# A change to a kernel

A Trainium2 kernel in raw Bass. Each change is traced through the code before it is run; then its result is given, and at the end why.

## The inputs

From the reference program:

~~~python
kernel_name = 'mk_conv_seq_d2_conv_nchw128_r2_251faa'
~~~

The reference program's inputs, by name, type and shape:

~~~text
x: float32 [8, 64, 64, 64]
L0_conv_k_td: float32 [9, 64, 64]
L0_conv_k_dt: float32 [9, 64, 64]
L0_conv_k_lr: float32 [9, 64, 64]
L0_conv_k_rl: float32 [9, 64, 64]
L1_conv_w_fc1: float32 [16, 64]
L1_conv_ln1_w: float32 [16]
L1_conv_ln1_b: float32 [16]
L1_conv_w_fc2: float32 [1600, 16]
L1_conv_ln2_w: float32 [64]
L1_conv_ln2_b: float32 [64]
L1_conv_w_expand: float32 [256, 64]
L1_conv_w_shrink: float32 [64, 256]
L1_conv_grn_gamma: float32 [256]
L1_conv_grn_beta: float32 [256]
~~~

## The kernel

This version passes the check below. Parts that the changes do not touch are left out, as marked.

~~~python
import math
from contextlib import ExitStack
import concourse.bass as bass
from concourse import mybir
F32 = mybir.dt.float32
F32R = mybir.dt.float32r
BF16 = mybir.dt.bfloat16
ALU = mybir.AluOpType
ACT = mybir.ActivationFunctionType
AX = mybir.AxisListType
P = 128
B, C, H, W = 8, 64, 64, 64
TAPS = 9
REACH = 2
OFFSETS = 2 * REACH + 1
WP, HP = W // 2, H // 2
PADDED = WP + 2 * REACH
LINE = B * WP
UNROLL = 12
ROWS_A_LOAD = 4
SLOTS = 4
# ... lines 22 to 26 left out
CR, CE = C // 4, 4 * C
HALVES = CE // P
EPS = 1e-6
T_GROUP = P // CR
T_GROUPS = -(-K * K // T_GROUP)
UNITS = 2 * B
ROWS = HP // 2
UCOLS = ROWS * W
CROWS = ROWS // 2
COLS = CROWS * W
SUBS = 2
STAT_COLS = UCOLS // 4 // SUBS
XW, XJ = W + K - 1, HP + 2
PE_TAPS = [(1, s) for s in range(K)]
DVE_TAPS = [("cross", 0), ("cross", 1), ("cross", 3), ("cross", 4), ("up", 0), ("up", 4), ("down", 0), ("down", 4),
# ... lines 42 to 44 left out
ACT_TAPS = [MIDDLE + SIDES, MIDDLE[::-1] + SIDES]
def build(nc, x, k_td, k_dt, k_lr, k_rl, fc1, ln1_w, ln1_b, fc2, ln2_w, ln2_b,
          expand, shrink, gamma, beta, out):
    with ExitStack() as ctx:
        ctx.enter_context(nc.allow_non_contiguous_dma(reason="small parameters and rows of images"))
        psum = ctx.enter_context(nc.psum_tensor("psum", [P, 8, 512], F32))
        bank = [psum[:, i, :] for i in range(8)]
        def sb(name, shape, dt=F32):
            return ctx.enter_context(nc.sbuf_tensor(name, shape, dt))
        kept = dict(
            x=sb("x", [P, B, HP, W]),
            ident=sb("ident", [P, P]),
# ... lines 57 to 60 left out
            mean_ce=sb("mean_ce", [P, 1]),
            fc1_t=sb("fc1_t", [P, CR]),
# ... lines 63 to 74 left out
def scans(nc, bank, kept, x, kernels, fc1, ln1_w, ln1_b, fc2, ln2_w, ln2_b,
          expand, shrink, gamma, beta):
    ident = kept["ident"]
# ... lines 78 to 80 left out
    with ExitStack() as ctx:
        def sb(name, shape, dt=F32):
            return ctx.enter_context(nc.sbuf_tensor(name, shape, dt))
        def sem(name):
            return ctx.enter_context(nc.semaphore(name))
# ... lines 86 to 122 left out
        first = [sum(counts[:s]) for s in range(4)]
# ... lines 124 to 147 left out
        def _(sp):
# ... lines 149 to 173 left out
            sp.dma_start(fc1_in[:, 1, :], fc1).then_inc(params, 16)
            for h in range(2):
                sp.dma_start(fc2_in[C * h:C * h + C, :],
                             fc2.rearrange("(c t) r -> c (t r)", t=K * K)).then_inc(params, 16)
                sp.dma_start(expand_in[:, :, h, :],
                             expand.rearrange("(m o) c -> o m c", m=HALVES)).then_inc(params, 16)
# ... lines 180 to 183 left out
            sp.dma_start(shrink_in[:, :], shrink).then_inc(params, 16)
            sp.dma_start(kept["gamma"][:, :], gamma.rearrange("(m o) -> o m", m=HALVES)).then_inc(params, 16)
            sp.dma_start(kept["beta"][:, :], beta.rearrange("(m o) -> o m", m=HALVES)).then_inc(params, 16)
            for i, v in enumerate((ln1_w, ln1_b)):
                sp.dma_start(kept["ln1_wb"][:, i, :],
                             v.rearrange("(a r) -> a r", a=1).to_broadcast([B, CR])).then_inc(params, 16)
            for n in range(STAGES, LOADS):
                sp.wait_ge(x_spread, 4 * (n - STAGES + 1))
                load(n)
        @block.gpsimd
        def _(pool):
            pool.memset(ident[:, :], 0.0).then_inc(ident_zero, 1)
# ... lines 196 to 204 left out
            pool.affine_select(out=own, in_=own, compare_op=ALU.is_ge, fill=0.0, base=0,
                               pattern=[[-CR, T_GROUP]], channel_multiplier=1).then_inc(mask_step, 1)
            pool.wait_ge(mask_step, 2)
            pool.affine_select(out=own, in_=own, compare_op=ALU.is_ge, fill=0.0, base=CR - 1,
                               pattern=[[CR, T_GROUP]], channel_multiplier=-1).then_inc(mask_step, 1)
# ... lines 210 to 216 left out
            def add_line(n, last_line):
                pool.wait_ge(line_done, n)
                pool.wait_ge(summed, n - first[3])
                pool.tensor_tensor(line_sum, line_sum, last_line, ALU.add).then_inc(summed, 1)
# ... lines 221 to 227 left out
            pool.wait_ge(line_done, first[3])
# ... lines 229 to 232 left out
        def _(act):
            def spread(i, n, part):
                g, p, v = part // 2, part % 2, n % STAGES
                load = STAGES * i + n
                rows = (by_w[:, :, ROWS_A_LOAD * load:ROWS_A_LOAD * (load + 1), :] if isinstance(i, int) else
# ... lines 238 to 245 left out
            def turn(r, j, hp, count):
                if count is not None:
                    act.wait_ge(line_done, count)
                for p in range(2):
                    o = by_h[C * hp:C * hp + C, :, :, :].rearrange("c b (i p) j -> c b i p j", p=2)
                    if isinstance(j, int):
                        dst = o[:, :, :, p, j]
                    else:
                        dst = o[:, :, :, p, bass.ds(j, 1)].rearrange("c b i a -> c b (i a)")
                    src = (by_w[C * p:C * p + C, :, r, :] if isinstance(r, int) else
                           by_w[C * p:C * p + C, :, bass.ds(r, 1), :].rearrange("c b a i -> c b (a i)"))
                    act.activation(dst, src, ACT.Copy).then_inc(turned, 1)
# ... lines 258 to 292 left out
            act.wait_ge(line_done, first[3])
            act.activation(kept_line(3, W - 1), line(3, W - 1), ACT.Copy)
        @block.vector
        def _(dve):
            dve.memset(taps[0:C, :, 0, 1, :], 0.0)
            dve.memset(taps[C:P, :, OFFSETS - 1, 0, :], 0.0).then_inc(taps_zero, 1)
            for t in (line_hi, line_lo):
                dve.memset(t[:, 0, :, :].bitcast(F32), 0.0)
                for i0 in (0, REACH + WP):
                    last = dve.memset(t[:, 1:SLOTS, :, i0:i0 + REACH].bitcast(F32), 0.0)
            last.then_inc(line_zero, 1)
# ... lines 304 to 325 left out
            part = slice(REACH, REACH + WP)
            as_lines = lambda t: t.rearrange("p (b i) -> p b i", b=B)
            def keep_line(s, k, slot):
                made = (slot + 1) % SLOTS
                dve.wait_ge(low_ready, first[s] + k + 1)
                dve.tensor_tensor(kept_line(s, row_of(s, k)), line_hi[:, made, :, part].bitcast(F32),
                                  line_lo[:, made, :, part].bitcast(F32), ALU.add).then_inc(line_done, 1)
            def high(s, k, slot):
# ... lines 334 to 339 left out
                dve.scalar_tensor_tensor(out=line_hi[:, (slot + 1) % SLOTS, :, part],
                                         in0=as_lines(line_ps[slot][:, 0:LINE]), scalar=0.0,
                                         in1=x_line, op0=ALU.max, op1=ALU.add).then_inc(high_ready, 1)
            def low(s, k, slot):
# ... lines 344 to 346 left out
                dve.scalar_tensor_tensor(out=line_lo[:, (slot + 1) % SLOTS, :, part],
                                         in0=as_lines(line_ps[slot][:, 0:LINE]), scalar=0.0,
                                         in1=as_lines(rest[:, slot % 2, :]), op0=ALU.max,
                                         op1=ALU.add).then_inc(low_ready, 1)
# ... lines 351 to 373 left out
            dve.wait_ge(line_done, first[2])
# ... lines 375 to 380 left out
        def _(pe):
            def main_product(s, k, slot):
# ... lines 383 to 385 left out
                for d in range(OFFSETS):
                    mm = pe.matmul(line_ps[slot][:, 0:LINE], taps_hi[:, s, d, :],
                                   line_hi[:, slot, :, d:d + WP], start=(d == 0), stop=(d == OFFSETS - 1))
                mm.then_inc(main_done, 1)
            def low_products(s, k, slot):
# ... lines 391 to 397 left out
                for d in range(OFFSETS):
                    mm = pe.matmul(line_ps[slot][:, 0:LINE], taps_hi[:, s, d, :],
                                   line_lo[:, slot, :, d:d + WP], start=False, stop=(d == OFFSETS - 1),
                                   skip_group_check=True)
                mm.then_inc(low_done, 1)
# ... lines 403 to 405 left out
            def scan(s):
# ... lines 407 to 412 left out
                pe.wait_ge(high_ready, first[s] + counts[s])
                low_products(s, counts[s] - 1, (first[s] + counts[s] - 1) % SLOTS)
            def prepare():
# ... lines 416 to 424 left out
                for g in range(T_GROUPS):
                    n = min(P, K * K * CR - g * P)
                    mm = pe.transpose(prep_ps[2][0:n, g * P:(g + 1) * P], fc2_in[:, g * P:g * P + n], ident[:, :])
                mm.then_inc(prep_mm, 1)
# ... lines 429 to 439 left out
def block_two(nc, psum, kept, out):
    x = kept["x"]
    conv_ps, exp_ps, out_ps, stat_ps = psum[:, 0:4, :], psum[:, 4:6, :], psum[:, 6, :], psum[:, 7, :]
    acc = conv_ps.rearrange("p (u c) (j w) -> p u (c j) w", u=2, w=W)
    with ExitStack() as ctx:
        def sb(name, shape, dt=F32):
            return ctx.enter_context(nc.sbuf_tensor(name, shape, dt))
        def sem(name):
            return ctx.enter_context(nc.semaphore(name))
        N_DVE, N_ACT = len(DVE_TAPS), len(ACT_TAPS[0])
        PART_STEPS = N_ACT - 1
# ... lines 451 to 458 stand in the diff
        dyn_hi = sb("dyn_hi", [P, 2, len(PE_TAPS), 2, C], F32R)
# ... lines 460 to 465 stand in the diff
        mean_sq = sb("mean_sq", [P, STAT_COLS])
        var = sb("var", [P, STAT_COLS])
        std = sb("std", [P, STAT_COLS])
        rstd = sb("rstd", [P, 2, STAT_COLS])
        rstd_wide = sb("rstd_wide", [P, UCOLS])
        normed = sb("normed", [P, 2, UCOLS])
        dump = sb("dump", [P, 2 * UCOLS], BF16)
        wide = sb("wide", [P, HALVES, 2, WIDE, UCOLS])
        energy = sb("energy", [P, HALVES, 2])
        resp = sb("resp", [P, 6, HALVES])
# ... lines 476 to 480 left out
        pooled = sb("pooled", [P, B])
# ... lines 482 to 488 left out
        tap_hi = sb("tap_hi", [P, B, len(PE_TAPS), 2], F32R)
        tap_lo = sb("tap_lo", [P, B, len(PE_TAPS), 2], F32R)
        rstd_dram = nc.dram_tensor("rstd_dram", [2, P, STAT_COLS], F32, kind="Internal").ap()
        pads = sem("pads")
# ... lines 493 to 495 left out
        pooled_ready = sem("pooled_ready")
# ... lines 497 to 499 left out
        own_ready = sem("own_ready")
        pool_mm = sem("pool_mm")
        taps_known = sem("taps_known")
# ... lines 503 to 508 stand in the diff
        tap_step = sem("tap_step")
        prod_ready = sem("prod_ready")
        part_step = sem("part_step")
        inner_ready = sem("inner_ready")
        squared = sem("squared")
        stats_done = sem("stats_done")
        mean_squared = sem("mean_squared")
        var_step = sem("var_step")
        std_ready = sem("std_ready")
# ... lines 518 to 523 stand in the diff
        energy_ready = sem("energy_ready")
        energy_summed = sem("energy_summed")
        resp_root = sem("resp_root")
        resp_step = sem("resp_step")
        resp_mean = sem("resp_mean")
# ... lines 529 to 535 stand in the diff
            w0, w1 = max(0, -dw), min(W, W - dw)
            j0, j1 = ROWS * h, ROWS * (h + 1)
            if kind == "up":
                lo = max(j0, 1)
                return (x[:, b, lo - 1:j1 - 1, w0 + dw:w1 + dw], slice(lo - j0, ROWS), slice(w0, w1),
                        tap_all[:, col, b:b + 1])
            if kind == "down":
                hi = min(j1, HP - 1)
                return (x[:, b, j0 + 1:hi + 1, w0 + dw:w1 + dw], slice(0, hi - j0), slice(w0, w1),
# ... lines 545 to 554 stand in the diff
            o = out.rearrange("b c (j p) w -> b p c j w", p=2)
            def cross(u):
                b, h = u // 2, u % 2
                if u >= 2:
                    sp.wait_ge(tap_step, N_DVE * (u - 1))
                lo, hi = max(ROWS * h - 1, 0), min(ROWS * (h + 1) + 1, HP)
                sp.dma_start(crossed[0:C, h, ROWS - (ROWS * (h + 1) - 1 - lo):ROWS, :],
                             x[C:P, b, lo:ROWS * (h + 1) - 1, :]).then_inc(crossed_loaded[h], 16)
                sp.dma_start(crossed[C:P, h, 0:hi - ROWS * h - 1, :],
                             x[0:C, b, ROWS * h + 1:hi, :]).then_inc(crossed_loaded[h], 16)
            def store(u):
                b, j = u // 2, ROWS * (u % 2)
# ... lines 567 to 572 stand in the diff
                    sp.wait_ge(rstd_spread, 32 * (u - 1))
                sp.dma_start(rstd_dram[u % 2], rstd[:, u % 2, :]).then_inc(rstd_stored[u % 2], 16)
                sp.wait_ge(rstd_stored[u % 2], 16 * (u // 2 + 1))
                if u > 0:
                    sp.wait_ge(normed_ready, u)
                rows = rstd_dram[u % 2].rearrange("(g q) n -> g (q n)", g=4)
                for h in range(2):
                    mine = rows[:, SUBS * h * STAT_COLS:SUBS * (h + 1) * STAT_COLS].rearrange("(a g) n -> a g n", a=1)
                    sp.dma_start(rstd_wide[C * h:C * h + C, :].rearrange("p (g n) -> p g n", g=4),
                                 mine.to_broadcast([C, 4, SUBS * STAT_COLS])).then_inc(rstd_spread, 16)
            cross(0)
            for s in SLOTS_RUN:
                if s - 1 in range(UNITS):
                    spread_rstd(s - 1)
                if s >= 5:
# ... lines 588 to 594 stand in the diff
                for w in (0, W + 2):
                    pool.memset(t[:, :, :, w:w + 2].bitcast(F32), 0.0)
            pool.memset(eps_col[:, :], EPS).then_inc(pads, 1)
            def split_low(u):
                pool.wait_ge(conv_done, 2 * (u - 1))
                pool.wait_ge(xhi_ready, u + 1)
                pool.tensor_tensor(x_lo[:, u % 2, :, 2:2 + W], x[:, u // 2, ROWS * (u % 2):ROWS * (u % 2 + 1), :],
                                   x_hi[:, u % 2, :, 2:2 + W].bitcast(F32), ALU.subtract).then_inc(xlo_ready, 1)
            def add_part(u, rows, cols, other):
                dst = part[:, u % 2, rows, cols]
                pool.tensor_tensor(dst, dst, other, ALU.add).then_inc(part_step, 1)
            def add_product(u, n):
                _, rows, cols, _ = place(u, *ACT_TAPS[u % 2][n])
                pool.wait_ge(prod_ready, N_ACT * (u + 1))
                if u + n > 1:
                    pool.wait_ge(part_step, PART_STEPS * u + n - 1)
                add_part(u, rows, cols, prod[:, n - 1, rows, cols])
            def add_inner(u):
                pool.wait_ge(part_step, PART_STEPS * (u + 1))
                pool.wait_ge(tap_step, N_DVE * (u + 1))
                dst = inner[:, u % INNERS, :, :]
                pool.tensor_tensor(dst, dst, part[:, u % 2, :, :], ALU.add).then_inc(inner_ready, 1)
            def make_dyn(b):
                shape = [P, 2 * len(PE_TAPS), C]
                diagonal = kept["ident_half"][:, :].rearrange("p (a c) -> p a c", a=1).to_broadcast(shape)
                if b >= 2:
                    pool.wait_ge(conv_done, 4 * (b - 1))
                for t, full in ((tap_hi, dyn_hi), (tap_lo, dyn_lo)):
                    t = t[:, b, :, :].bitcast(F32).rearrange("p t (o a) -> p (t o) a", a=1).to_broadcast(shape)
                    last = pool.tensor_tensor(full[:, b % 2, :, :, :].rearrange("p t o c -> p (t o) c"),
                                              diagonal, t, ALU.mult)
                last.then_inc(dyn_ready, 1)
            def norm(u):
                pool.wait_ge(rstd_spread, 32 * (u + 1))
                if u > 1:
                    pool.wait_ge(exp_done, 4 * (u - 1))
                image = inner[:, u % INNERS, :, :].rearrange("p j w -> p (j w)")
# ... lines 632 to 650 stand in the diff
                if u >= 2:
                    act.wait_ge(conv_done, 2 * (u - 1))
                act.activation(x_hi[:, u % 2, :, 2:2 + W], x[:, u // 2, ROWS * (u % 2):ROWS * (u % 2 + 1), :],
                               ACT.Copy).then_inc(xhi_ready, 1)
            def product(u, n):
                src, rows, cols, weight = place(u, *ACT_TAPS[u % 2][n])
                if n == 0:
                    if u > 1:
                        act.wait_ge(inner_ready, u - 1)
                    dst = part[:, u % 2, rows, cols]
                else:
                    if u >= 1:
                        act.wait_ge(part_step, PART_STEPS * (u - 1) + n)
                    dst = prod[:, n - 1, rows, cols]
                act.activation(dst, src, ACT.Copy, scale=weight).then_inc(prod_ready, 1)
            def square(u):
                act.wait_ge(inner_ready, u + 1)
                if u > 0:
                    act.wait_ge(stats_done, u)
                act.activation(squares[:, :], inner[:, u % INNERS, :, :].rearrange("p j w -> p (j w)"),
                               ACT.Square).then_inc(squared, 1)
            def square_mean(u):
                act.wait_ge(stats_done, u + 1)
                act.activation(mean_sq[:, :], stat_ps[:, 0:STAT_COLS], ACT.Square).then_inc(mean_squared, 1)
            def root(u):
                act.wait_ge(var_step, VAR_STEPS * (u + 1))
                if u > 0:
                    act.wait_ge(rstd_ready, u)
                act.activation(std[:, :], var[:, :], ACT.Sqrt, bias=eps_col[:, :]).then_inc(std_ready, 1)
            def root_energy(b):
                act.wait_ge(energy_summed, b + 1)
                if b > 0:
                    act.wait_ge(resp_step, RESP_STEPS * b)
                act.activation(resp[:, 1, :], resp[:, 0, :], ACT.Sqrt).then_inc(resp_root, 1)
            def gelu(u, m, c):
                act.wait_ge(exp_done, 4 * u + 2 * m + c + 1)
                if m == 0 and u >= WIDE:
                    act.wait_ge(out_done, 2 * (u - WIDE) + c + 1)
                act.activation(wide[:, m, :, u % WIDE, c * COLS:(c + 1) * COLS], exp_set(4 * u + 2 * m + c),
                               ACT.Gelu, bias=expand_bias[:, m:m + 1]).then_inc(gelu_done, 1)
            def add_squares(u, m):
                b, h = u // 2, u % 2
                act.wait_ge(gelu_done, 4 * u + 2 * (m + 1))
                if h == 0 and b > 0:
                    act.wait_ge(energy_summed, b)
                if u + m > 0:
                    act.wait_ge(energy_ready, 2 * u + m)
                act.activation(dump[:, :].rearrange("p (a n) -> p a n", a=2),
                               wide[:, m, :, u % WIDE, :], ACT.Square,
# ... lines 700 to 710 stand in the diff
            act.wait_ge(taps_known, 1)
            for s in SLOTS_RUN:
                w, e, n = s - 1, s - 2, s - 3
                if n in range(UNITS):
                    add_squares(n, 1)
                if 2 <= s + 2 < UNITS:
                    split_high(s + 2)
                if w in range(UNITS):
                    square(w)
                if s + 1 < UNITS:
                    product(s + 1, 0)
                if w in range(UNITS):
                    square_mean(w)
                    root(w)
                if n in range(UNITS) and n % 2 == 1:
                    root_energy(n // 2)
                for i, between in enumerate(((1, 2), (), (3,), ())):
                    if e in range(UNITS):
                        gelu(e, i // 2, i % 2)
                    if i == 1 and e in range(UNITS):
                        add_squares(e, 0)
# ... lines 732 to 737 stand in the diff
            def link(ins):
                n_chain[0] += 1
                ins.then_inc(chain, 1)
                dve.wait_ge(chain, n_chain[0])
            def split_low(u):
                dve.wait_ge(xhi_ready, u + 1)
                dve.tensor_tensor(x_lo[:, u, :, 2:2 + W], x[:, 0, ROWS * u:ROWS * (u + 1), :],
                                  x_hi[:, u, :, 2:2 + W].bitcast(F32), ALU.subtract).then_inc(xlo_first, 1)
# ... lines 746 to 756 stand in the diff
                    dve.wait_ge(conv_done, 2 * (u + 1))
                    dve.wait_ge(crossed_loaded[u % 2], 32 * (u // 2 + 1))
                else:
# ... lines 760 to 769 stand in the diff
                    dve.wait_ge(std_ready, u)
                squares_mean = stat_ps[:, STAT_COLS:2 * STAT_COLS]
                dve.tensor_tensor(var[:, :], squares_mean, mean_sq[:, :], ALU.subtract).then_inc(var_step, 1)
                dve.wait_ge(var_step, VAR_STEPS * u + 1)
                dve.scalar_tensor_tensor(out=var[:, :], in0=var[:, :], scalar=0.0, in1=squares_mean, op0=ALU.max,
                                         op1=ALU.min).then_inc(var_step, 1)
            def make_rstd(u):
                dve.wait_ge(std_ready, u + 1)
# ... lines 778 to 790 stand in the diff
                dve.scalar_tensor_tensor(out=resp[:, 4, :], in0=resp[:, 1, :], scalar=resp[:, 3, 0:1],
                                         in1=kept["gamma"][:, :], op0=ALU.mult, op1=ALU.mult).then_inc(resp_step, 1)
                dve.wait_ge(resp_step, n + 3)
                dve.tensor_scalar(resp[:, 5, :], resp[:, 4, :], 1.0, None, ALU.add).then_inc(resp_step, 1)
                dve.wait_ge(resp_step, n + 4)
                shape = [P, HALVES, C]
                dve.tensor_tensor(shrink_now[:, :, :], kept["shrink_t"][:, :, :],
                                  resp[:, 5, :].rearrange("p (m a) -> p m a", a=1).to_broadcast(shape),
                                  ALU.mult).then_inc(resp_step, 1)
            def finish(u, c):
                k = 2 * u + c
                b, j = u // 2, ROWS * (u % 2) + CROWS * c
                dve.wait_ge(out_done, k + 1)
                here = x[:, b, j:j + CROWS, :].rearrange("p j w -> p (j w)")
                dve.scalar_tensor_tensor(out=here, in0=out_bank(k), scalar=out_bias[:, :], in1=here,
                                         op0=ALU.add, op1=ALU.add).then_inc(finished, 1)
            dve.tensor_reduce(pooled[:, :], kept["line_sum"][:, :, :], AX.X, ALU.add).then_inc(pooled_ready, 1)
            dve.memset(crossed[0:C, 0, 0, :], 0.0)
            link(dve.memset(crossed[C:P, 1, ROWS - 1, :], 0.0))
            dve.wait_ge(pool_mm, 1)
# ... lines 811 to 821 left out
            dve.tensor_tensor(hid_each[:, :, :], hid[:, 2:3, :].to_broadcast(shape),
                              kept["ln1_wb"][:, 1:2, :].to_broadcast(shape), ALU.add).then_inc(hid_ready, 1)
            dve.wait_ge(pool_mm, 2)
            shape = [P, T_GROUP, B]
            dve.tensor_tensor(hid_own[:, :, :],
                              out_ps[:, 2 * CR:2 * CR + B].rearrange("p (a b) -> p a b", a=1).to_broadcast(shape),
                              kept["own_t"][:, :].rearrange("p (t a) -> p t a", a=1).to_broadcast(shape),
                              ALU.mult).then_inc(own_ready, 1)
            split_low(1)
            dve.wait_ge(pool_mm, 3)
            link(dve.tensor_copy(tap_all[:, :, :].rearrange("p t b -> p (t b)"), stat_ps[:, 0:K * K * B]))
            for pi in range(2):
                half = slice(C * pi, C * pi + C)
                for po in range(2):
                    row = pi - po + 2
                    last = dve.tensor_copy(tap[half, :, :, po].rearrange("p b s -> p s b"),
                                           tap_all[half, row * K:(row + 1) * K, :])
            link(last)
            link(dve.tensor_copy(tap_hi[:, :, :, :], tap[:, :, :, :]))
            link(dve.tensor_tensor(tap_lo[:, :, :, :], tap[:, :, :, :], tap_hi[:, :, :, :].bitcast(F32), ALU.subtract))
            make_dyn()
# ... lines 843 to 848 stand in the diff
                def take(n):
                    if s in range(UNITS):
                        for i in range(taken[0], min(taken[0] + n, N_DVE)):
                            take_tap(s, i)
                    taken[0] += n
                take(2)
                if v >= 0:
                    finish(v, 0)
# ... lines 857 to 859 left out
                if w in range(UNITS):
                    make_var(w)
                take(1)
                if w in range(UNITS):
                    make_rstd(w)
                take(1)
                if v >= 0:
                    finish(v, 1)
                take(1)
# ... lines 869 to 876 stand in the diff
            for m in range(HALVES):
                pe.matmul(exp_ps[:, 1, m:m + 1], kept["expand_t"][0:C, m, :], kept["ln2"][0:C, 1:2], start=True, stop=True)
            for hp in range(2):
                for m in range(HALVES):
# ... lines 881 to 888 stand in the diff
                      kept["ident"][0:B, 0:B], start=True, stop=True).then_inc(pool_mm, 1)
            pe.wait_ge(own_ready, 1)
            for g in range(T_GROUPS):
                n = min(T_GROUP, K * K - T_GROUP * g)
                mm = pe.matmul(stat_ps[:, g * T_GROUP * B:(g * T_GROUP + n) * B], kept["fc2_t"][0:n * CR, g, :],
                               hid_own[0:n * CR, 0:n, :].rearrange("k t b -> k (t b)"), start=True, stop=True)
            mm.then_inc(pool_mm, 1)
            PIECES = 3
            def convolve(u, piece):
                b = u // 2
                c, piece = divmod(piece, PIECES)
                if piece == 0 and c == 0:
                    if u >= 2:
                        pe.wait_ge(tap_step, N_DVE * (u - 1))
                        pe.wait_ge(xlo_ready, u - 1)
# ... lines 904 to 915 stand in the diff
                                   start=((n, part) == products[0]), stop=((n, part) == products[-1]))
                if piece == PIECES - 1:
                    mm.then_inc(conv_done, 1)
            def statistics(u):
                pe.wait_ge(squared, u + 1)
                if u > 0:
                    pe.wait_ge(var_step, VAR_STEPS * u)
                flat = inner[:, u % INNERS, :, :].rearrange("p j w -> p (j w)")
                for n, image in enumerate((flat, squares)):
                    for k in range(SUBS):
                        for g in range(4):
                            at = (g * SUBS + k) * STAT_COLS
                            mm = pe.matmul(stat_ps[32 * g:32 * g + 32, n * STAT_COLS:(n + 1) * STAT_COLS],
# ... lines 929 to 942 stand in the diff
                    pe.wait_ge(gelu_done, e - EXP_SETS + 1)
                for hp in range(2):
                    half = slice(C * hp, C * hp + C)
                    mm = pe.matmul(exp_set(e)[:, hp, :], expand_w[half, m, :], normed[half, u % 2, c * COLS:(c + 1) * COLS],
                                   start=True, stop=True)
                mm.then_inc(exp_done, 1)
            def respond(b):
                pe.wait_ge(resp_root, b + 1)
# ... lines 951 to 957 stand in the diff
                k = 2 * u + c
# ... lines 959 to 966 stand in the diff
                                       wide[:, m, hp, u % WIDE, c * COLS:(c + 1) * COLS],
                                       start=(m == 0), stop=(m == HALVES - 1))
                mm.then_inc(out_done, 1)
            for s in SLOTS_RUN:
                u, w, e, n, v = s + 1, s - 1, s - 2, s - 3, s - 5
                def conv(piece):
                    if u < UNITS:
# ... lines 974 to 983 left out
                if w in range(UNITS):
                    statistics(w)
# ... lines 986 to 989 left out
                conv(3)
                if n in range(UNITS) and n % 2 == 1:
                    respond(n // 2)
                at_e(1, 0)
# ... lines 994 to 999 stand in the diff
_OUT = ((8, 64, 64, 64), 'float32')
def kernel(**inputs):
    import numpy as _np
    import concourse.bacc as _bacc
# ... lines 1004 to 1016 left out
~~~

## The check

Each version is built for the chip and then run in the instruction-level simulator with its race detector on. The run must end, and the outputs must be finite and agree with the reference within bounds. A version can fail by a data race, a semaphore race, a deadlock, NaN or inf, wrong values, a read of memory that it has not written, or a refusal by the build. The simulator fills memory that was never written with NaN and refuses most reads of bytes that still belong to an earlier tile. The race detector takes semaphore waits and drains, with what follows from them, as order. Queue order serves between TensorE's matmuls and transposes, except in the row-tile case below; on another engine it does not order a compute instruction's write after an earlier compute instruction's read, whatever the distance. It also counts as data races, when nothing orders them, two engines on one PSUM bank and 32-partition quadrant, reads included; two matmuls from different row tiles of one tiling mode into one bank and quadrant; and two Pool instructions in which different Q7 cores both read or both write the same 16 partitions, the cores being counted from each operand's start partition. A wait on an engine's compute instruction covers its earlier compute instructions. Most reads of SBUF or PSUM bytes last written under another tensor's name are refused, padding included.

## Change 1, to the kernel above

~~~diff
--- before.py
+++ after.py
@@ -451,8 +451,9 @@
         VAR_STEPS = 2
         WIDE = 3
         INNERS = 2
-        EXP_SETS = 3
-        FREE_CONV = 4 * (UNITS - 2)
+        EXP_SETS = 2
+        LAST = UNITS - 1
+        FREE_CONV = 4 * (LAST - 1)
         RESP_STEPS = 5
         x_hi = sb("x_hi", [P, 2, ROWS, XW], F32R)
         x_lo = sb("x_lo", [P, 2, ROWS, XW], F32R)
@@ -460,6 +461,7 @@
         dyn_lo = sb("dyn_lo", [P, 2, len(PE_TAPS), 2, C], F32R)
         crossed = sb("crossed", [P, 2, ROWS, W])
         prod = sb("prod", [P, PART_STEPS, ROWS, W])
+        spread = prod[:, 0, :, :].rearrange("p j w -> p (j w)").rearrange("p (g k c) -> p g k c", k=SUBS, c=P)
         part = sb("part", [P, 2, ROWS, W])
         inner = sb("inner", [P, INNERS, ROWS, W])
         squares = sb("squares", [P, UCOLS])
@@ -503,6 +505,7 @@
         xhi_ready = sem("xhi_ready")
         xlo_first = sem("xlo_first")
         xlo_ready = sem("xlo_ready")
+        dyn_first = sem("dyn_first")
         dyn_ready = sem("dyn_ready")
         crossed_loaded = [sem(f"crossed_loaded{i}") for i in range(2)]
         conv_done = sem("conv_done")
@@ -518,6 +521,8 @@
         rstd_ready = sem("rstd_ready")
         rstd_stored = [sem(f"rstd_stored{i}") for i in range(2)]
         rstd_spread = sem("rstd_spread")
+        spread_made = sem("spread_made")
+        wide_done = sem("wide_done")
         normed_ready = sem("normed_ready")
         exp_done = sem("exp_done")
         gelu_done = sem("gelu_done")
@@ -529,7 +534,7 @@
         out_done = sem("out_done")
         finished = sem("finished")
         stored = sem("stored")
-        SLOTS_RUN = range(-1, UNITS + 5)
+        SLOTS_RUN = range(-1, UNITS)
         def place(u, kind, col):
             b, h = u // 2, u % 2
             dw = col - 2
@@ -545,10 +550,14 @@
                         tap_all[:, (K - 1) * K + col, b:b + 1])
             return crossed[:, h, :, w0 + dw:w1 + dw], slice(0, ROWS), slice(w0, w1), tap_cross[:, col, b:b + 1]
         def exp_set(e):
-            first = 4 if e < FREE_CONV else (4, 0, 2)[(e - FREE_CONV) % EXP_SETS]
+            first = 4 if e < FREE_CONV else (4, 0)[(e - FREE_CONV) % EXP_SETS]
             return psum[:, first:first + 2, :]
         def out_bank(k):
-            return out_ps if k < 4 * (B - 1) else psum[:, 4 + k % 4, :]
+            if k < 2 * (LAST - 3):
+                return out_ps
+            return psum[:, (6, 7, 6, 7, 4, 5, 0, 1)[k - 2 * (LAST - 3)], :]
+        def resp_col(b):
+            return stat_ps[:, 2 * STAT_COLS:2 * STAT_COLS + 1] if b < B - 1 else psum[:, 3, 0:1]
         block = ctx.enter_context(nc.Block())
         @block.sync
         def _(sp):
@@ -567,6 +576,11 @@
                 sp.wait_ge(finished, 2 * (u + 1))
                 for p in range(2):
                     sp.dma_start(o[b, p][:, j:j + ROWS, :], x[C * p:C * p + C, b, j:j + ROWS, :]).then_inc(stored, 16)
+            def store_chunk(u, c):
+                b, j = u // 2, ROWS * (u % 2) + CROWS * c
+                sp.wait_ge(finished, 2 * u + c + 1)
+                for p in range(2):
+                    sp.dma_start(o[b, p][:, j:j + CROWS, :], x[C * p:C * p + C, b, j:j + CROWS, :]).then_inc(stored, 16)
             def spread_rstd(u):
                 sp.wait_ge(rstd_ready, u + 1)
                 if u > 1:
@@ -588,7 +602,12 @@
                     store(s - 5)
                 if s + 2 < UNITS:
                     cross(s + 2)
-            sp.wait_ge(stored, 32 * UNITS)
+            for u in range(LAST - 4, LAST - 1):
+                store(u)
+            for u in range(LAST - 1, UNITS):
+                for c in range(2):
+                    store_chunk(u, c)
+            sp.wait_ge(stored, 32 * (UNITS + 2))
         @block.gpsimd
         def _(pool):
             for t in (x_hi, x_lo):
@@ -632,19 +651,27 @@
                 pool.tensor_tensor(normed[:, u % 2, :], image, rstd_wide[:, :], ALU.mult).then_inc(normed_ready, 1)
             pool.wait_ge(taps_known, 1)
             pool.wait_ge(dyn_ready, 1)
-            for s in range(UNITS + 2):
+            def make_spread():
+                pool.wait_ge(part_step, PART_STEPS * UNITS)
+                for k in range(SUBS):
+                    row = kept["ident"][:, :].rearrange("p (g h k a) -> p g h k a", g=4, k=SUBS, a=1)[:, :, 0:2, k, :]
+                    pool.tensor_copy(spread[:, :, k, :].rearrange("p g (h c) -> p g h c", c=C),
+                                     row.to_broadcast([P, 4, 2, C])).then_inc(spread_made, 1)
+            for s in range(UNITS):
                 w, e = s - 1, s - 2
-                if w in range(UNITS):
+                if w >= 0:
                     add_inner(w)
                 if e >= 0:
                     norm(e)
-                if s < UNITS:
-                    for n in range(1, N_ACT):
-                        add_product(s, n)
+                for n in range(1, N_ACT):
+                    add_product(s, n)
                 if s + 2 < UNITS:
                     split_low(s + 2)
                 if s % 2 == 0 and s // 2 + 1 < B:
                     make_dyn(s // 2 + 1)
+            make_spread()
+            add_inner(LAST)
+            norm(LAST - 1)
         @block.scalar
         def _(act):
             def split_high(u):
@@ -700,11 +727,11 @@
                                accum_out=energy[:, m, h:h + 1]).then_inc(energy_ready, 1)
             split_high(0)
             split_high(1)
+            act.wait_ge(pads, 1)
             act.wait_ge(weights_mm, 1)
             act.activation(expand_w[:, :, :], exp_ps[:, 0, 0:HALVES * P].rearrange("p (m o) -> p m o", m=HALVES), ACT.Copy)
             act.activation(expand_bias[:, :], exp_ps[:, 1, 0:HALVES], ACT.Copy)
             act.activation(out_bias[:, :], exp_ps[:, 1, HALVES:HALVES + 1], ACT.Copy).then_inc(weights_ready, 1)
-            act.wait_ge(pads, 1)
             act.wait_ge(hid_var, 1)
             act.activation(hid_stat[:, 2:3], hid_stat[:, 1:2], ACT.Sqrt, bias=eps_col[0:B, :],
                            scale=1.0 / CR).then_inc(hid_sd, 1)
@@ -732,6 +759,15 @@
                     for p in between:
                         if s + 1 < UNITS:
                             product(s + 1, p)
+            add_squares(LAST - 2, 1)
+            square(LAST)
+            square_mean(LAST)
+            root(LAST)
+            root_energy(B - 2)
+            for u in (LAST - 1, LAST):
+                for i in range(4):
+                    gelu(u, i // 2, i % 2)
+            root_energy(B - 1)
         @block.vector
         def _(dve):
             n_chain = [0]
@@ -746,11 +782,10 @@
             def make_dyn():
                 shape = [P, 2 * len(PE_TAPS), C]
                 diagonal = kept["ident_half"][:, :].rearrange("p (a c) -> p a c", a=1).to_broadcast(shape)
-                for t, full in ((tap_hi, dyn_hi), (tap_lo, dyn_lo)):
+                for t, full, ready in ((tap_hi, dyn_hi, dyn_first), (tap_lo, dyn_lo, dyn_ready)):
                     t = t[:, 0, :, :].bitcast(F32).rearrange("p t (o a) -> p (t o) a", a=1).to_broadcast(shape)
-                    last = dve.tensor_tensor(full[:, 0, :, :, :].rearrange("p t o c -> p (t o) c"),
-                                             diagonal, t, ALU.mult)
-                last.then_inc(dyn_ready, 1)
+                    dve.tensor_tensor(full[:, 0, :, :, :].rearrange("p t o c -> p (t o) c"),
+                                      diagonal, t, ALU.mult).then_inc(ready, 1)
             def take_tap(u, i):
                 src, rows, cols, weight = place(u, *DVE_TAPS[i])
                 if i == 0:
@@ -760,10 +795,21 @@
                     dve.wait_ge(tap_step, N_DVE * u + i)
                 if i == N_DVE - 1 and u >= INNERS:
                     dve.wait_ge(normed_ready, u - INNERS + 1)
+                if u == 0:
+                    src, rows = src[:, CROWS - rows.start:rows.stop - rows.start, :], slice(CROWS, rows.stop)
                 here = acc[:, u % 2, rows, cols]
-                dst = inner[:, u % INNERS, :, :] if i == N_DVE - 1 else here
+                dst = inner[:, u % INNERS, rows, :] if i == N_DVE - 1 else here
                 dve.scalar_tensor_tensor(out=dst, in0=src, scalar=weight, in1=here, op0=ALU.mult,
                                          op1=ALU.add).then_inc(tap_step, 1)
+            def first_chunk():
+                dve.wait_ge(conv_done, 1)
+                dve.wait_ge(crossed_loaded[0], 32)
+                for i in range(N_DVE):
+                    src, rows, cols, weight = place(0, *DVE_TAPS[i])
+                    here = slice(rows.start, CROWS)
+                    dst = inner[:, 0, here, :] if i == N_DVE - 1 else acc[:, 0, here, cols]
+                    link(dve.scalar_tensor_tensor(out=dst, in0=src[:, 0:CROWS - rows.start, :], scalar=weight,
+                                                  in1=acc[:, 0, here, cols], op0=ALU.mult, op1=ALU.add))
             def make_var(u):
                 dve.wait_ge(mean_squared, u + 1)
                 if u > 0:
@@ -778,13 +824,25 @@
                 if u > 1:
                     dve.wait_ge(rstd_stored[u % 2], 16 * (u // 2))
                 dve.reciprocal(rstd[:, u % 2, :], std[:, :]).then_inc(rstd_ready, 1)
+            def norm(c):
+                dve.wait_ge(wide_done, c + 1)
+                dve.tensor_tensor(normed[:, LAST % 2, c * COLS:(c + 1) * COLS],
+                                  inner[:, LAST % INNERS, c * CROWS:(c + 1) * CROWS, :].rearrange("p j w -> p (j w)"),
+                                  psum[:, 2 + c, :], ALU.mult).then_inc(normed_ready, 1)
+            def add_squares(u, m):
+                dve.wait_ge(gelu_done, 4 * u + 2 * (m + 1))
+                dve.wait_ge(energy_ready, 2 * u + m)
+                dve.wait_ge(energy_summed, B - 1)
+                grown = wide[:, m, :, u % WIDE, :]
+                dve.tensor_tensor_reduce(dump[:, :].rearrange("p (a n) -> p a n", a=2), grown, grown, 1.0, 0.0,
+                                         ALU.mult, ALU.add, energy[:, m, u % 2:u % 2 + 1]).then_inc(energy_ready, 1)
             def sum_energy(b):
                 dve.wait_ge(energy_ready, 4 * (b + 1))
                 dve.tensor_reduce(resp[:, 0, :], energy[:, :, :], AX.X, ALU.add).then_inc(energy_summed, 1)
             def respond(b):
                 n = RESP_STEPS * b
                 dve.wait_ge(resp_mean, b + 1)
-                dve.tensor_scalar(resp[:, 2, 0:1], stat_ps[:, 2 * STAT_COLS:2 * STAT_COLS + 1], EPS, None, ALU.add).then_inc(resp_step, 1)
+                dve.tensor_scalar(resp[:, 2, 0:1], resp_col(b), EPS, None, ALU.add).then_inc(resp_step, 1)
                 dve.wait_ge(resp_step, n + 1)
                 dve.reciprocal(resp[:, 3, 0:1], resp[:, 2, 0:1]).then_inc(resp_step, 1)
                 dve.wait_ge(resp_step, n + 2)
@@ -843,6 +901,7 @@
             dve.tensor_copy(tap_cross[0:C, :, :], tap_all[0:C, K:2 * K, :])
             link(dve.tensor_copy(tap_cross[C:P, :, :], tap_all[C:P, 3 * K:4 * K, :]))
             dve.sem_inc(taps_known, 1)
+            first_chunk()
             for s in SLOTS_RUN:
                 w, n, v = s - 1, s - 3, s - 5
                 taken = [0]
@@ -869,8 +928,31 @@
                 if n in range(UNITS) and n % 2 == 1:
                     respond(n // 2)
                 take(N_DVE)
+            finish(LAST - 4, 0)
+            sum_energy(B - 2)
+            make_var(LAST)
+            make_rstd(LAST)
+            finish(LAST - 4, 1)
+            respond(B - 2)
+            norm(0)
+            norm(1)
+            add_squares(LAST - 1, 0)
+            finish(LAST - 3, 0)
+            add_squares(LAST - 1, 1)
+            finish(LAST - 3, 1)
+            add_squares(LAST, 0)
+            finish(LAST - 2, 0)
+            add_squares(LAST, 1)
+            sum_energy(B - 1)
+            respond(B - 1)
+            finish(LAST - 2, 1)
+            for u in (LAST - 1, LAST):
+                for c in range(2):
+                    finish(u, c)
         @block.tensor
         def _(pe):
+            pe.wait_ge(pooled_ready, 1)
+            pe.matmul(out_ps[0:B, 0:CR], pooled[:, :], kept["fc1_t"][:, :], start=True, stop=True).then_inc(pool_mm, 1)
             for m in range(HALVES):
                 pe.matmul(exp_ps[:, 0, m * P:(m + 1) * P], kept["centre"][:, :, :].rearrange("p o c -> p (o c)"),
                           kept["expand_t"][:, m, :], start=True, stop=True)
@@ -881,8 +963,6 @@
                     mm = pe.matmul(exp_ps[C * hp:C * hp + C, 1, HALVES:HALVES + 1], kept["shrink_t"][:, m, :],
                                    kept["beta"][:, m:m + 1], start=(m == 0), stop=(m == HALVES - 1))
             mm.then_inc(weights_mm, 1)
-            pe.wait_ge(pooled_ready, 1)
-            pe.matmul(out_ps[0:B, 0:CR], pooled[:, :], kept["fc1_t"][:, :], start=True, stop=True).then_inc(pool_mm, 1)
             pe.wait_ge(hid_ready, 1)
             pe.matmul(out_ps[:, 2 * CR:2 * CR + B],
                       hid_each[:, :, :].rearrange("b t r -> b (t r)"),
@@ -904,12 +984,16 @@
                     else:
                         pe.wait_ge(pads, 1)
                         pe.wait_ge(xlo_first, u + 1)
-                    if u % 2 == 0:
+                    if u == 0:
+                        pe.wait_ge(dyn_first, 1)
+                    elif u % 2 == 0:
                         pe.wait_ge(dyn_ready, b + 1)
                 products = [(n, part) for n in range(len(PE_TAPS)) for part in range(3)]
                 per = len(products) // PIECES
                 for n, part in products[per * piece:per * (piece + 1)]:
                     _, col = PE_TAPS[n]
+                    if (u, c, n, part) == (0, 0, 0, 2):
+                        pe.wait_ge(dyn_ready, 1)
                     weight, image = ((dyn_hi, x_hi), (dyn_hi, x_lo), (dyn_lo, x_hi))[part]
                     mm = pe.matmul(conv_ps[:, 2 * (u % 2) + c, :], weight[:, b % 2, n, :, :].rearrange("p o c -> p (o c)"),
                                    image[:, u % 2, CROWS * c:CROWS * (c + 1), col:col + W],
@@ -929,14 +1013,25 @@
                                            kept["pick"][:, SUBS - 1 - k:SUBS - 1 - k + 32],
                                            image[:, at:at + STAT_COLS], start=(k == 0), stop=(k == SUBS - 1))
                 mm.then_inc(stats_done, 1)
+            def widen(c):
+                if c == 0:
+                    pe.wait_ge(rstd_ready, UNITS)
+                    pe.wait_ge(spread_made, SUBS)
+                    pe.wait_ge(tap_step, N_DVE * UNITS)
+                for g in range(2):
+                    for k in range(SUBS):
+                        at = (g * SUBS + k) * STAT_COLS
+                        mm = pe.matmul(psum[:, 2 + c, at:at + STAT_COLS], spread[:, 2 * c + g, k, :], rstd[:, LAST % 2, :],
+                                       start=True, stop=True)
+                mm.then_inc(wide_done, 1)
             def expand(u, m, c):
                 e = 4 * u + 2 * m + c
                 if e == 0:
                     pe.wait_ge(weights_ready, 1)
-                if c == 0 and m == 0:
-                    pe.wait_ge(normed_ready, u + 1)
+                if m == 0 and (c == 0 or u == LAST):
+                    pe.wait_ge(normed_ready, u + 1 + c)
                 if e == FREE_CONV + 1:
-                    pe.wait_ge(tap_step, N_DVE * UNITS)
+                    pe.wait_ge(tap_step, N_DVE * LAST)
                 if 0 < e <= FREE_CONV:
                     pe.wait_ge(gelu_done, e)
                 elif e >= FREE_CONV + EXP_SETS:
@@ -951,7 +1046,7 @@
                 if b > 0:
                     pe.wait_ge(resp_step, RESP_STEPS * b)
                 for m in range(HALVES):
-                    mm = pe.matmul(stat_ps[:, 2 * STAT_COLS:2 * STAT_COLS + 1], kept["mean_ce"][:, :].to_broadcast([P, P]), resp[:, 1, m:m + 1],
+                    mm = pe.matmul(resp_col(b), kept["mean_ce"][:, :].to_broadcast([P, P]), resp[:, 1, m:m + 1],
                                    start=(m == 0), stop=(m == HALVES - 1))
                 mm.then_inc(resp_mean, 1)
             def shrink(u, c):
@@ -959,8 +1054,10 @@
                 b, q = k // 4, k % 4
                 if q == 0:
                     pe.wait_ge(resp_step, RESP_STEPS * (b + 1))
+                elif k < 2 * (LAST - 3) + 1:
+                    pe.wait_ge(finished, k)
                 elif k < 4 * (B - 1):
-                    pe.wait_ge(finished, k)
+                    pe.wait_ge(finished, k - 1)
                 for m in range(HALVES):
                     for hp in range(2):
                         mm = pe.matmul(out_bank(k)[C * hp:C * hp + C, :], shrink_now[:, m, :],
@@ -994,6 +1091,28 @@
                 conv(4)
                 conv(5)
                 at_e(1, 1)
+            shrink(LAST - 4, 0)
+            statistics(LAST)
+            expand(LAST - 1, 0, 0)
+            expand(LAST - 1, 0, 1)
+            shrink(LAST - 4, 1)
+            respond(B - 2)
+            widen(0)
+            widen(1)
+            expand(LAST - 1, 1, 0)
+            expand(LAST - 1, 1, 1)
+            expand(LAST, 0, 0)
+            expand(LAST, 0, 1)
+            shrink(LAST - 3, 0)
+            expand(LAST, 1, 0)
+            expand(LAST, 1, 1)
+            shrink(LAST - 3, 1)
+            shrink(LAST - 2, 0)
+            shrink(LAST - 2, 1)
+            respond(B - 1)
+            for u in (LAST - 1, LAST):
+                for c in range(2):
+                    shrink(u, c)
 _INS = ['x', 'L0_conv_k_td', 'L0_conv_k_dt', 'L0_conv_k_lr', 'L0_conv_k_rl', 'L1_conv_w_fc1', 'L1_conv_ln1_w',
         'L1_conv_ln1_b', 'L1_conv_w_fc2', 'L1_conv_ln2_w', 'L1_conv_ln2_b', 'L1_conv_w_expand',
         'L1_conv_w_shrink', 'L1_conv_grn_gamma', 'L1_conv_grn_beta']
~~~

### Trace

1. Hunks in order.
   - Constants: `EXP_SETS` 3→2, `LAST`=15, `FREE_CONV`=56.
   - `spread` is a view of `prod[:, 0]`.
   - New semaphores `dyn_first`, `spread_made`, `wide_done`.
   - `SLOTS_RUN` becomes -1..15.
   - `exp_set` alternates banks 4-5 and 0-1 from e=56; `out_bank` uses 6,7,6,7,4,5,0,1 for k=24..31; `resp_col` moves to bank 3 for b=7.
   - Sync: tail stores, `store_chunk`, and a new final count.
   - Pool: `make_spread`, and its tail.
   - ACT: `pads` wait moved earlier, and a tail.
   - DVE: `make_dyn` on two semaphores, `take_tap` split at u=0, `first_chunk`, `norm`, `add_squares`, and a tail.
   - PE: pooled matmul moved first, `dyn_first` wait, `widen`, `expand` waits, `resp_col`, `shrink` waits, and a tail.

2. Loop ranges. With s up to 15, the loop covers w≤14, e≤13, n≤12 and v≤10. The tails therefore owe statistics(15), expand 14-15, squares (13,1), 14 and 15, responses 6-7, and shrink/finish of units 11-15. The printed tails contain each once. Before the tails, `out_done` reaches 22 and `gelu_done` 56.

3. `spread`. `prod[:, 0]` holds 1024 columns = 4·2·128. `make_spread` waits for `part_step` 48, so the last read of `prod[:, 0]` by `add_product(15, 1)` is complete. Ident column 32g+2h+k is copied over the 64 columns of half h, so the matmul delivers `rstd[32g+2h+k]` at column 256g+128k. That is the layout the DRAM path gives `rstd_wide`. Two Pool copies each increment `spread_made`, and `widen` waits for 2. Both matmul operands are F32. Closed.

4. Does `widen` collide on banks 2-3? Unit 15 convolves there; `pe.wait_ge(tap_step, N_DVE * UNITS)` closes DVE's use. DVE `norm(c)` waits `wide_done` c+1. The later bank-3 write of `respond(7)` needs `resp_root` 8, which comes after `sum_energy(7)`, itself after `norm(1)` on DVE. Closed.

5. Can two engines' increments of `normed_ready` mix? Pool `norm(14)` makes 15. PE waits for 15 in `expand(14,0,0)` before `widen`, and DVE increments only after `wide_done`. So 16 and 17 come from DVE in order. For `energy_ready`, ACT ends at 28, and DVE waits for 28, 29, 30, 31 in turn. Closed.

6. Bank 7. The k=25 product writes stat_ps's bank. k=24 first waits for `resp_step` 35, after DVE read `resp_col(6)`. `respond(6)` itself waits for `resp_root` 7; ACT issues that after `root(15)`, which waited for `var_step` 32. Closed. Bank 6 at k=26 waits for `finished` 25, and bank 7 at k=27 for `finished` 26. k=28..31 follow `resp_step` 40, which follows all 64 gelus. Closed.

7. `first_chunk`. It waits for `conv_done` 1 and touches bank 0 rows only, while PE may write bank 1. For "up" at unit 0, rows are 1..16; the first part takes source rows 0..7 and `take_tap` takes 7..15, so the two parts meet. Each step is linked by `chain`. `tap_step` still rises N_DVE for u=0. Closed.

8. Stores: 14 units at 32 plus 2 units at 64 is 576, and 32·18 = 576. Closed.

9. Tail as far as unit 14.
   - PE: shrink(11,0) makes `out_done` 23, then come statistics(15), expand e=56 (`gelu_done` 56 is present), e=57 (`tap_step` only), and shrink(11,1), which waits for `finished` 23. DVE supplies that first in its tail. `out_done` becomes 24.
   - ACT: gelu(14,0,0) needs `out_done` 23 and gelu(14,0,1) needs 24, both available.
   - `respond(6)` and both `widen` calls proceed: `rstd_ready` 16 needs `rstd_stored[1]` 112, which units 1,3,..,13 give.
   - e=58 waits for `gelu_done` 57 and e=59 for 58; gelu(14,0,1) depends on nothing later in PE's queue. This part moves.

10. Tail for unit 15. Does the smaller `EXP_SETS` close a cycle with the `wide` ring? PE order is `expand(LAST, 0, 0)`, `expand(LAST, 0, 1)`, `shrink(LAST - 3, 0)`, `expand(LAST, 1, 0)`, `expand(LAST, 1, 1)`, `shrink(LAST - 3, 1)`.
    - e=60 waits for `gelu_done` 59, e=61 waits for 60. Both are unit 14's gelus.
    - shrink(12,0), k=24, waits for `resp_step` 35 and makes `out_done` 25.
    - e=62 waits for `gelu_done` 61, i.e. gelu(15,0,0). Its wait is `out_done` 2·(15-3)+0+1 = 25. Present, so e=62 runs.
    - e=63 waits, by `pe.wait_ge(gelu_done, e - EXP_SETS + 1)`, for 63-2+1 = 62, i.e. gelu(15,0,1).
    - ACT runs gelus in the order (0,0), (0,1), (1,0), (1,1). At (15,0,1), `act.wait_ge(out_done, 2 * (u - WIDE) + c + 1)` asks for 2·12+1+1 = 26.
    - `out_done` 26 is the product of k=25, i.e. shrink(12,1), which stands after expand(15,1,1) in PE's own stream.

11. Could another increment release it? `out_done` rises only at the end of `shrink`, once a call; 22 from the loop, 23 and 24 from unit 11, 25 from shrink(12,0). `finish` waits for k+1 of the same counter, which confirms the numbering. `gelu_done` before gelu(15,0,1) is 61: 60 through unit 14, plus one. PE needs 62, and ACT needs 26. Neither can move, and DVE stops at `finish(LAST - 3, 1)`, which also wants `out_done` 26. With three sets, e=63 would have asked only for 61, so the new `EXP_SETS` and the printed order make the cycle together.

12. Weighing. The cycle between PE at e=63 and ACT at gelu(15,0,1) depends on no timing and occurs on every schedule. No race, illegal operand or unwritten read was found in the printed lines ahead of it. The positional form of `tensor_tensor_reduce` is the only open build question; the Trainium skill does not say how it is spelled. The forecast is that the run stops with PE, ACT, DVE and then sync waiting for ever.

Verdict before the run: it deadlocks (chance of passing: 3 in 100).

### Result

The version deadlocked.

~~~text
DeadlockException: Deadlock detected!
simulate(): machine quiescent with 44 timeline(s) still parked — deadlock:
  core 0 I-4201: parked on SemWait { wait: SyncWait { sync_type: semaphore, id: 170, ant_name: Some("finished"), wait_mode: sem_ge_imm, wait_value: Some(26), wait_reg: None }, receive_overhead_ns: 0 }
  core 0 I-5080: parked on SemWait { wait: SyncWait { sync_type: semaphore, id: 169, ant_name: Some("out_done"), wait_mode: sem_ge_imm, wait_value: Some(26), wait_reg: None }, receive_overhead_ns: 8 }
  core 0 I-5810: parked on SemWait { wait: SyncWait { sync_type: semaphore, id: 169, ant_name: Some("out_done"), wait_mode: sem_ge_imm, wait_value: Some(26), wait_reg: None }, receive_overhead_ns: 7 }
  core 0 I-7040: parked on SemWait { wait: SyncWait { sync_type: semaphore, id: 163, ant_name: Some("gelu_done"), wait_mode: sem_ge_imm, wait_value: Some(62), wait_reg: None }, receive_overhead_ns: 29 }
[cut]
~~~

## Trying a fix

Steps 10 and 11 found it: `gelu_done` 62 is PE at e=63, the two `out_done` 26 lines are ACT's gelu(15,0,1) and DVE's `finish(LAST - 3, 1)`, and `finished` 26 is sync's store(12). The message is cut there. `shrink(LAST - 3, 1)` must precede `expand(LAST, 1, 1)`.

~~~diff
--- before.py
+++ after.py
@@ -1106,6 +1106,6 @@
             shrink(LAST - 3, 0)
             expand(LAST, 1, 0)
+            shrink(LAST - 3, 1)
             expand(LAST, 1, 1)
-            shrink(LAST - 3, 1)
             shrink(LAST - 2, 0)
             shrink(LAST - 2, 1)
~~~

The moved shrink, k=25, waits only for `finished` 24, which DVE gives before `respond(B - 2)`. It makes `out_done` 26, so ACT reaches `gelu_done` 62 and e=63 runs. Bank 7 is free, because k=24 already waited for `resp_step` 35. No count changes, and the remaining shrinks, squares and the last response find their waits met. The risk is a race or wrong value in the tail, or a wrong value in `first_chunk`, that the deadlock hid. Chance of passing: 86 in 100.

The patched version passed the check.

The pass confirms that, in the simulator, the tail ends with `shrink(LAST - 3, 1)` ahead of `expand(LAST, 1, 1)` and that no race or wrong value was hidden behind the deadlock; the patched version was not run on a chip. The patch cures the fault. It forbids no order that could have run, since e = 63 could never run before k = 25, and the two sets and the new tails stay. The printed tail shows no second place to mend.

## Why change 1 failed

The rule comes from the code: a semaphore wait at the head of an in-order instruction stream must be releasable without any instruction queued behind it. A chip would hang as well (not run); the Trainium skill's "Debugging Trainium Hangs" lists unsatisfiable semaphore waits as a cause.

Before the change, `EXP_SETS = 3` made e = 63 ask for 61, which gelu(15, 0, 0) supplies without k = 25; the `shrink` call sites of that version are not printed.

The trace in hindsight. The forecast was right. Step 10 decided it, and step 11 ruled out another source of either count. The build question over `tensor_tensor_reduce` in step 12 is settled: the version built and was simulated, and the patched version passes with that call unchanged. The same pass supports the closures on `widen`, `resp_col`, bank 7 and the 576 store count, in the simulator only. The loop's `out_done` of 22 in steps 2 and 9 leans on partly left-out shrink calls; the parked waits are consistent with it.

To carry over. When a ring of buffers is shortened or an engine's stream is reordered by hand, write out the value of each wait that the change touches, the last units included, and check that what releases it does not depend, directly or through other engines, on an instruction queued behind that wait on the same engine.
